# A change to a kernel

A Trainium2 kernel in raw Bass. Each change is traced through the code before it is run; then its result is given, and at the end why.

## The inputs

The reference program's inputs, by name, type and shape:

~~~text
x: float32 [96, 512]
src: int32 [1536]
dst: int32 [1536]
edge_type_2: int32 [1536]
edge_type_8: int32 [1536]
edge_weight: float32 [1536]
L0_gnn_Wq: float32 [512, 512]
L0_gnn_Wk: float32 [512, 512]
L0_gnn_Wv: float32 [512, 512]
L0_gnn_bq: float32 [512]
L0_gnn_bk: float32 [512]
L0_gnn_bv: float32 [512]
L1_gnn_basis1: float32 [30, 512, 512]
L1_gnn_att1: float32 [2, 30]
L1_gnn_gate_w1: float32 [2, 512, 1]
L1_gnn_root1: float32 [512, 512]
L1_gnn_bias1: float32 [512]
L1_gnn_basis2: float32 [30, 512, 512]
L1_gnn_att2: float32 [2, 30]
L1_gnn_gate_w2: float32 [2, 512, 1]
L1_gnn_root2: float32 [512, 512]
L1_gnn_bias2: float32 [512]
L2_gnn_W1: float32 [512, 1024]
L2_gnn_a_src1: float32 [4, 256]
L2_gnn_a_dst1: float32 [4, 256]
L2_gnn_b1: float32 [1024]
L2_gnn_W2: float32 [1024, 1024]
L2_gnn_a_src2: float32 [4, 256]
L2_gnn_a_dst2: float32 [4, 256]
L2_gnn_b2: float32 [1024]
L2_gnn_Wfc: float32 [1024, 512]
L2_gnn_bfc: float32 [512]
L3_gnn_basis0: float32 [4, 512, 512]
L3_gnn_comp0: float32 [8, 4]
L3_gnn_bias0: float32 [512]
L3_gnn_loop0: float32 [512, 512]
L3_gnn_basis1: float32 [4, 512, 512]
L3_gnn_comp1: float32 [8, 4]
L3_gnn_bias1: float32 [512]
L3_gnn_loop1: float32 [512, 512]
~~~

## The kernel

This version passes the check below.

~~~python
from contextlib import ExitStack
import concourse.bass as bass
from concourse import mybir
F32 = mybir.dt.float32
BF16 = mybir.dt.bfloat16
I32 = mybir.dt.int32
ALU = mybir.AluOpType
ACT = mybir.ActivationFunctionType
X = mybir.AxisListType.X
N = 96
D = 512
E = 1536
P = 128
EC = E // P
KC = D // P
HEADS, HD = 8, 64
NB, NR = 30, 2
BLOCKS = 4
BP = NB * BLOCKS
GROUPS, STEPS = 4, 4
TILE = BLOCKS * GROUPS * STEPS
TILES = D // TILE
HALVES = 2
SLOTS = 8
LOOP_TILES = SLOTS // HALVES
GH, GC = 4, 256
GD = GH * GC
ET, EB = 8, 4
EPS = 1e-5
ABSENT = -1e30
ROW_BV, ROW_L1B, ROW_B1, ROW_B2, ROW_BFC, ROW_L3B = 0, 1, 3, 5, 7, 8
ROWS = 10
def gnn_blocks(nc, io, out):
    with ExitStack() as ctx:
        def sb(name, shape, dt=F32):
            return ctx.enter_context(nc.sbuf_tensor(name, shape, dt))
        def sem(name):
            return ctx.enter_context(nc.semaphore(name))
        ring = sb("ring", [P, SLOTS, 8 * D])
        early = sb("early", [P, 8 * D])
        wv = early[:, 0:4 * D].rearrange("p (k f) -> p k f", k=KC)
        root1 = early[:, 4 * D:8 * D].rearrange("p (k f) -> p k f", k=KC)
        avec = early[0:N, :].rearrange("p (g f) -> p g f", g=4)
        late = sb("late", [P, KC * 5 * N + 128])
        root2 = late[:, 0:4 * D].rearrange("p (k f) -> p k f", k=KC)
        bvec = late[0:N, :].rearrange("p (g f) -> p g f", g=2)
        zT = late[:, 0:KC * 5 * N].rearrange("p (k f) -> p k f", k=KC)
        wqk = sb("wqk", [P, 2, KC, HD])
        mixed = sb("mixed", [N, NR, TILES * P])
        gat_h = mixed[:, 0, :]
        gat_o = mixed[:, 1, :]
        yT = sb("yT", [P, TILES, N])
        y_now = sb("y_now", [P, LOOP_TILES, N])
        w_sb = sb("w_sb", [P, 2, D])
        x = sb("x", [N, D])
        h = sb("h", [N, D])
        hT = sb("hT", [P, 8, N])
        v = yT[0:N].rearrange("p t n -> p (t n)")[:, 0:D]
        qk = y_now[0:HD, 0:2, :]
        ident = sb("ident", [P, P])
        iota = sb("iota", [P, N])
        ones = sb("ones", [N, N])
        uniform = sb("uniform", [N, N])
        rows = sb("rows", [ROWS, D])
        bqk = sb("bqk", [1, 2, HD])
        gate_rows = sb("gate_rows", [2 * NR, D])
        gateT = sb("gateT", [P, KC, 2 * NR])
        edge_i = sb("edge_i", [P, 4, EC], I32)
        edge_f = sb("edge_f", [P, 4, EC])
        weight = sb("weight", [P, EC])
        comp = sb("comp", [P, 2, ET * EB])
        att_rows = sb("att_rows", [2 * NR, NB])
        att_p = sb("att_p", [BP, 2 * NR])
        same_block = sb("same_block", [BP, BLOCKS])
        att_w = sb("att_w", [BP, 2, 160])
        edge_area = sb("edge_area", [P, 3 * EC * N // 2])
        hots = edge_area[:].bitcast(BF16).rearrange("p (a e n) -> p a e n", a=3, e=EC)
        src_hot, dst_hot, src_hot0 = hots[:, 0], hots[:, 1], hots[:, 2]
        src_c = sb("src_c", [P, 2, N])
        mix3 = sb("mix3", [N, 2, 5 * N])
        is_rel0 = sb("is_rel0", [P, EC])
        has_edge = sb("has_edge", [N, N])
        relT = sb("relT", [N, NR, N])
        gat_count = sb("gat_count", [N, N])
        absent = sb("absent", [N, N])
        is_type = sb("is_type", [P, EC, ET])
        typed = sb("typed", [P, EC, EB, ET])
        coef = sb("coef", [P, EC, 2, EB])
        work = sb("work", [P, 2, 2 * EB * N])
        score = work[0:N, 0, 0:GH * N].rearrange("p (g s) -> p g s", g=GH)
        score2 = work[0:N, 0, GH * N:2 * GH * N].rearrange("p (g s) -> p g s", g=GH)
        alphaT = work[0:N, 1, 0:GH * N].rearrange("p (g s) -> p g s", g=GH)
        dot_out = [work[0:N, 1, GH * N:GH * N + GC], typed[0:N].rearrange("p e b t -> p (e b t)")[:, 0:GC]]
        expand = work[0:2 * NR, 1, GH * N + GC:GH * N + GC + BP].rearrange("p (b k) -> p b k", b=NB)
        avec_rows = work[0:LOOP_TILES].rearrange("p a f -> p (a f)")[:, 2 * N:16 * N].rearrange(
            "p (i f) -> p i f", i=2)[:, :, 0:D]
        al = sb("al", [N, 2, GH])
        stat = sb("stat", [N, 32])
        z_exp = sb("z_exp", [N, NR])
        gate = sb("gate", [N, NR])
        bank = [ctx.enter_context(nc.psum_tensor(f"bank{i}", [P, D], F32)) for i in range(8)]
        W1 = ring[:, 0, :].rearrange("p (k f) -> p k f", k=4)
        W2 = ring[:, 1:3, :].rearrange("p s (k f) -> p (s k) f", k=4)
        Wfc = ring[:, 3, :].rearrange("p (k f) -> p k f", k=8)
        conv_w = [[ring[:, slot, c * 4 * D:(c + 1) * 4 * D].rearrange("p (k f) -> p k f", k=KC) for slot, c in at]
                  for at in (((4, 0), (4, 1), (5, 0), (5, 1), (6, 0)), ((7, 0), (7, 1), (0, 0), (0, 1), (6, 1)))]
        names = """x_in edges_in rel_in wqk_in wv_in bias_in bqk_in rows_in avec_in gate_in att_in etype_in weight_in comp_in
            root1_in root2_in w1_in w1b_in w2_in w2b_in wfc_in b0a_in b0b_in loops_in b1a_in b1b_in out_done
            ident_ready iota_ready consts_ready edges_float hots_ready hot0_ready
            half_free w_copied y_ready contracted
            counts_done rel_ready edge_mask gat_mask
            ln_stats ln_var ln_rstd ln_centred h_ready hT_done hT_ready low_done low_ready high_done high_ready
            qk_done qk_ready v_done v_ready scores_done masked max_ready exp_ready att_norm att_turned att_turned_ready
            attn_done x_ready
            expand_ready attp_done attp_ready block_ready attw_zero attw_ready gateT_done gateT_ready
            gates_done z_ready gate_p1 gate_ready mixed_zero mixed_ready yT_done yT_a yT_ready agg_started
            coef_steps coef_ready hot_c_ready hot_w_ready hot_w_used mix_ready
            avec_done avec_ready
            bvec_done bvec_ready proj_done src_dots dst_dots diag_ready e_done softmax_step s_masked s_exp
            gat_h_ready alpha_ready alpha_sum gat_rcp alpha_turned alphaT_ready
            gat_out gat_low_ready gat_h2_ready gat_h3_ready
            fc_done zT_done zT_dve zT_act conv_done result_ready""".split()
        s = {n: sem(n) for n in names}
        half_in = [sem(f"half_in{i}") for i in range(SLOTS)]
        block = ctx.enter_context(nc.Block())
        def row(ap):
            return ap.rearrange("(a f) -> a f", a=1)
        def chunked(w):
            return w.rearrange("(k p) f -> p k f", p=P)
        BN, MEAN, VAR, VAR_EPS, RSTD, NEG_MAX, EXP_SUM, EXP_RCP, NEG_HALF = 0, 6, 7, 10, 11, 8, 9, 12, 16
        GAT_MAX, GAT_SUM, GAT_RCP = 20, 24, 28
        def pick(r, of=ROWS):
            return ident[0:of, r:r + 1].broadcast_to([of, N])
        def rstd_pow(pool, n):
            pool.wait_ge(s["consts_ready"], 1)
            pool.wait_ge(s["ln_var"], n)
            nc.gpsimd.tensor_tensor(stat[:, RSTD:RSTD + 1], stat[:, VAR_EPS:VAR_EPS + 1],
                                    stat[:, NEG_HALF:NEG_HALF + 1], ALU.pow).then_inc(s["ln_rstd"], 1)
        def copy_low(act, g):
            act.wait_ge(s["low_done"], g + 1)
            nc.scalar.copy(hT[:, 0:4, :], bank[3][:, 0:4 * N].rearrange("p (k n) -> p k n", k=4)
                           ).then_inc(s["low_ready"], 1)
        def evacuate(engine, head):
            to = gat_o[:, head * GC:(head + 1) * GC]
            ps = (bank[4], bank[4], bank[4], bank[5])[head][0:N, head % 2 * GC:(head % 2 + 1) * GC]
            scale = stat[:, GAT_RCP + head:GAT_RCP + head + 1]
            if engine is nc.scalar:
                return engine.activation(to, ps, ACT.Relu, scale=scale)
            return engine.tensor_scalar(to, ps, scale, 0.0, ALU.mult, ALU.max)
        def edge_coefficients(dve):
            dve.wait_ge(s["etype_in"], 16)
            dve.wait_ge(s["comp_in"], 32)
            dve.wait_ge(s["weight_in"], 16)
            nc.vector.tensor_copy(edge_f[:, 3, :], edge_i[:, 3, :]).then_inc(s["coef_steps"], 1)
            dve.wait_ge(s["coef_steps"], 1)
            nc.vector.tensor_tensor(is_type[:], edge_f[:, 3, :].unsqueeze(2).broadcast_to([P, EC, ET]),
                                    iota[:, 0:ET].unsqueeze(1).broadcast_to([P, EC, ET]), ALU.is_equal
                                    ).then_inc(s["coef_steps"], 1)
            dve.wait_ge(s["coef_steps"], 2)
            for layer in range(2):
                nc.vector.tensor_tensor(
                    typed[:], is_type[:].unsqueeze(2).broadcast_to([P, EC, EB, ET]),
                    comp[:, layer, :].rearrange("p (t b) -> p b t", t=ET).unsqueeze(1).broadcast_to([P, EC, EB, ET]),
                    ALU.mult).then_inc(s["coef_steps"], 1)
                dve.wait_ge(s["coef_steps"], 3 + 2 * layer)
                nc.vector.tensor_reduce(coef[:, :, layer, :], typed[:], X, ALU.add).then_inc(s["coef_steps"], 1)
                dve.wait_ge(s["coef_steps"], 4 + 2 * layer)
            both = coef[:].rearrange("p e l b -> p e (l b)")
            nc.vector.tensor_tensor(both, both, weight[:].unsqueeze(2).broadcast_to([P, EC, 2 * EB]), ALU.mult
                                    ).then_inc(s["coef_ready"], 1)
        def gat_softmax(dve, g, half):
            n = 2 * g + half + 1
            heads = slice(2 * half, 2 * half + 2)
            sc, sc2 = score[:, heads, :], score2[:, heads, :]
            def step(ins, k):
                ins.then_inc(s["softmax_step"], 1)
                dve.wait_ge(s["softmax_step"], 4 * (n - 1) + k)
            def per_head(ap):
                return ap.unsqueeze(2).broadcast_to([N, 2, N])
            def every_head(ap):
                return ap.unsqueeze(1).broadcast_to([N, 2, N])
            def dots(side, done):
                for head in (2 * half, 2 * half + 1):
                    nc.vector.tensor_tensor_reduce(
                        out=dot_out[head % 2], in0=gat_bank(g, half)[0:N, head % 2 * GC:(head % 2 + 1) * GC],
                        in1=avec[:, 2 * g + side, head * GC:(head + 1) * GC], scale=1.0, scalar=0.0,
                        op0=ALU.mult, op1=ALU.add, accum_out=al[:, side, head:head + 1]).then_inc(s[done], 1)
            def sum_up(m):
                pair = slice(2 * ((m - 1) % 2), 2 * ((m - 1) % 2) + 2)
                cols = slice(pair.start, pair.stop)
                dve.wait_ge(s["alpha_ready"], m)
                nc.vector.tensor_reduce(stat[:, GAT_SUM + cols.start:GAT_SUM + cols.stop], score2[:, pair, :], X, ALU.add
                                        ).then_inc(s["alpha_sum"], 1)
                dve.wait_ge(s["alpha_sum"], m)
                nc.vector.reciprocal(stat[:, GAT_RCP + cols.start:GAT_RCP + cols.stop],
                                     stat[:, GAT_SUM + cols.start:GAT_SUM + cols.stop]).then_inc(s["gat_rcp"], 1)
            dve.wait_ge(s["avec_ready"], 8)
            dve.wait_ge(s["bvec_ready"], 4)
            dve.wait_ge(s["proj_done"], n)
            if n > 1:
                dve.wait_ge(s["dst_dots"], 2 * (n - 1))
            dots(0, "src_dots")
            dve.wait_ge(s["src_dots"], 2 * n)
            nc.vector.tensor_tensor(sc, every_head(ident[0:N, 0:N]), per_head(al[:, 0, heads]), ALU.mult
                                    ).then_inc(s["diag_ready"], 1)
            dots(1, "dst_dots")
            if half:
                sum_up(n - 1)
            dve.wait_ge(s["dst_dots"], 2 * n)
            dve.wait_ge(s["e_done"], n)
            step(nc.vector.tensor_tensor(sc, bank[5][0:N, 2 * half * N:(2 * half + 2) * N].rearrange("p (g n) -> p g n", g=2),
                                         per_head(al[:, 1, heads]), ALU.add), 1)
            step(nc.vector.scalar_tensor_tensor(out=sc2, in0=sc, scalar=0.2, in1=sc, op0=ALU.mult, op1=ALU.max), 2)
            step(nc.vector.tensor_tensor(sc, sc2, every_head(absent[:]), ALU.add), 3)
            gat_max = stat[:, GAT_MAX + heads.start:GAT_MAX + heads.stop]
            step(nc.vector.tensor_reduce(gat_max, sc, X, ALU.max), 4)
            nc.vector.tensor_tensor(sc, sc, per_head(gat_max), ALU.subtract).then_inc(s["s_masked"], 1)
            cols = slice(half * D, (half + 1) * D)
            nc.vector.tensor_tensor(gat_h[:, cols], gat_bank(g, half)[0:N, :], bvec[:, g, cols], ALU.add
                                    ).then_inc(s["gat_h_ready"], 1)
            dve.wait_ge(s["s_exp"], n)
            nc.vector.tensor_tensor(sc2, sc2, every_head(gat_count[:]), ALU.mult).then_inc(s["alpha_ready"], 1)
            if half:
                sum_up(n)
        def gat_bank(g, half):
            return bank[((0, 1), (7, 2))[g][half]]
        def basis_product(pe, layer, it, u, half):
            slot = HALVES * u + half
            pe.wait_ge(half_in[slot], it * 16 + (layer * TILES // LOOP_TILES + 1) * 16)
            for step in range(STEPS // HALVES):
                q = half * (STEPS // HALVES) + step
                for j in range(GROUPS):
                    c = (j * (STEPS // HALVES) + step) * D
                    mm = nc.tensor.matmul(bank[u % 2][32 * j:32 * j + 32, :],
                                          att_w[:, layer, q * 32:(q + 1) * 32], ring[0:BP, slot, c:c + D],
                                          start=(q == 0), stop=(q == STEPS - 1))
            mm.then_inc(s["half_free"], 1)
        def contract(pe, layer, it, u):
            mm_tile = it * LOOP_TILES + (layer * TILES + u + 1)
            pe.wait_ge(s["w_copied"], mm_tile)
            pe.wait_ge(s["y_ready"], mm_tile)
            nc.tensor.matmul(bank[2][0:N, :], y_now[:, u, :], w_sb[:, u % 2, :], start=False, stop=True,
                             skip_group_check=True).then_inc(s["contracted"], 1)
        def open_edge_mixes(pe):
            pe.wait_ge(s["yT_ready"], 2)
            for n in range(2):
                nc.tensor.matmul(bank[6 + n][0:N, 0:EB * N], ident[0:1, 1:N + 1],
                                 ones[0:1, :].unsqueeze(1).broadcast_to([1, EB, N]), start=True, stop=True,
                                 skip_group_check=True)
        def edge_mix(pe, c, b):
            pe.wait_ge(s["hot_c_ready"], c + 1)
            pe.wait_ge(s["hot_w_ready"], c + 1)
            for n in range(2):
                mm = nc.tensor.matmul(bank[6 + n][0:N, 0:EB * N], src_c[:, b, :],
                                      work[:, b, n * EB * N:(n + 1) * EB * N], start=False, stop=True,
                                      skip_group_check=True)
            mm.then_inc(s["hot_w_used"], 1)
        def gat_vector(pe, it, u):
            nc.tensor.matmul(bank[3 + u % 2][0:N, :],
                             pick(u, LOOP_TILES), avec_rows[:, bass.ds(it, 1), :], start=True, stop=True).then_inc(s["avec_done"], 1)
        def gat_biases(pe):
            pe.wait_ge(s["rows_in"], 16 * 5)
            for g in range(4):
                if g >= 2:
                    pe.wait_ge(s["bvec_ready"], g - 1)
                nc.tensor.matmul(bank[3 + g % 2][0:N, :], pick(ROW_B1 + g), rows[:], start=True, stop=True
                                 ).then_inc(s["bvec_done"], 1)
        def late_loads(sp):
            sp.dma_start(edge_i[:, 3, :], io["edge_type_8"].rearrange("(p c) -> p c", p=P)).then_inc(s["etype_in"], 16)
            sp.dma_start(weight[:], io["edge_weight"].rearrange("(p c) -> p c", p=P)).then_inc(s["weight_in"], 16)
            for layer in range(2):
                sp.dma_start(comp[:, layer, :], io[f"L3_gnn_comp{layer}"].rearrange("t b -> (t b)").partition_broadcast(P)
                              ).then_inc(s["comp_in"], 16)
            single = ((ROW_BFC, "L2_gnn_bfc"), (ROW_L3B, "L3_gnn_bias0"), (ROW_L3B + 1, "L3_gnn_bias1"))
            double = ((ROW_B1, io["L2_gnn_b1"]), (ROW_B2, io["L2_gnn_b2"]))
            for r, name in single:
                sp.dma_start(rows[r:r + 1, :], row(io[name])).then_inc(s["rows_in"], 16)
            for r, ap in double:
                sp.dma_start(rows[r:r + 2, :], ap.rearrange("(a f) -> a f", a=2)).then_inc(s["rows_in"], 16)
            sp.dma_start(root2, chunked(io["L1_gnn_root2"])).then_inc(s["root2_in"], 16)
        @block.sync
        def _(sp):
            sp.dma_start(x[:], io["x"]).then_inc(s["x_in"], 16)
            for n, w in enumerate((io["L0_gnn_Wq"], io["L0_gnn_Wk"])):
                sp.dma_start(wqk[:, n, :, :], chunked(w)[:, :, D - HD:D]).then_inc(s["wqk_in"], 16)
            for n, name in enumerate(("bq", "bk")):
                sp.dma_start(bqk[:, n, :], row(io[f"L0_gnn_{name}"])[:, D - HD:D]).then_inc(s["bqk_in"], 16)
            sp.dma_start(rows[ROW_BV:ROW_BV + 1, :], row(io["L0_gnn_bv"])).then_inc(s["bias_in"], 16)
            sp.dma_start(wv, chunked(io["L0_gnn_Wv"])).then_inc(s["wv_in"], 16)
            for r in range(2):
                sp.dma_start(rows[ROW_L1B + r:ROW_L1B + r + 1, :], row(io[f"L1_gnn_bias{r + 1}"])).then_inc(s["bias_in"], 16)
            sp.dma_start(root1, chunked(io["L1_gnn_root1"])).then_inc(s["root1_in"], 16)
            for layer, basis in enumerate((io["L1_gnn_basis1"], io["L1_gnn_basis2"])):
                if layer:
                    late_loads(sp)
                view = basis.rearrange("b (t k j h q) o -> t h b k j (q o)", t=TILES, k=BLOCKS, j=GROUPS, h=HALVES)
                with sp.Fori(0, TILES // LOOP_TILES) as it:
                    for slot in range(SLOTS):
                        sp.wait_ge(s["half_free"], it * SLOTS + (layer * TILES * HALVES + slot + 1))
                        tile = view[bass.ds(it * LOOP_TILES + slot // HALVES, 1), slot % HALVES]
                        sp.dma_start(ring[0:BP, slot, :].rearrange("p (j f) -> p j f", j=GROUPS),
                                     tile.rearrange("t b k j f -> (t b) k j f")).then_inc(half_in[slot], 16)
            def slot_free(slot):
                sp.wait_ge(s["half_free"], 2 * TILES * HALVES + slot + 1)
            w1, w2 = chunked(io["L2_gnn_W1"]), chunked(io["L2_gnn_W2"])
            slot_free(0)
            sp.dma_start(W1[:, :, 0:D], w1[:, :, 0:D]).then_inc(s["w1_in"], 16)
            sp.dma_start(W1[:, :, D:GD], w1[:, :, D:GD]).then_inc(s["w1b_in"], 16)
            slot_free(1)
            sp.dma_start(W2[:, 0:4, :], w2[:, 0:4, :]).then_inc(s["w2_in"], 16)
            slot_free(2)
            sp.dma_start(W2[:, 4:8, :], w2[:, 4:8, :]).then_inc(s["w2b_in"], 16)
            slot_free(3)
            sp.dma_start(Wfc, chunked(io["L2_gnn_Wfc"])).then_inc(s["wfc_in"], 16)
            def bases(to, basis, b):
                return sp.dma_start(to, basis[b:b + 2].rearrange("b (k p) f -> p (b k) f", p=P))
            slot_free(4)
            bases(ring[:, 4, :].rearrange("p (c f) -> p c f", c=8), io["L3_gnn_basis0"], 0).then_inc(s["b0a_in"], 16)
            slot_free(5)
            bases(ring[:, 5, :].rearrange("p (c f) -> p c f", c=8), io["L3_gnn_basis0"], 2).then_inc(s["b0b_in"], 16)
            slot_free(6)
            sp.dma_start(conv_w[0][4], chunked(io["L3_gnn_loop0"])).then_inc(s["loops_in"], 16)
            sp.dma_start(conv_w[1][4], chunked(io["L3_gnn_loop1"])).then_inc(s["loops_in"], 16)
            slot_free(7)
            bases(ring[:, 7, :].rearrange("p (c f) -> p c f", c=8), io["L3_gnn_basis1"], 0).then_inc(s["b1a_in"], 16)
            sp.wait_ge(s["proj_done"], 2)
            bases(ring[:, 0, :].rearrange("p (c f) -> p c f", c=8), io["L3_gnn_basis1"], 2).then_inc(s["b1b_in"], 16)
            sp.wait_ge(s["result_ready"], 1)
            sp.dma_start(out, x[:]).then_inc(s["out_done"], 16)
            sp.wait_ge(s["out_done"], 16)
        @block.gpsimd
        def _(pool):
            nc.gpsimd.memset(stat[0:1, 13:14], 0.0).then_inc(s["half_free"], SLOTS)
            nc.gpsimd.memset(stat[0:1, 14:15], 0.0).then_inc(s["contracted"], LOOP_TILES)
            nc.gpsimd.memset(stat[0:1, 15:16], 0.0).then_inc(s["hot_w_used"], 2)
            nc.gpsimd.iota(iota[:], [[1, N]], base=0, channel_multiplier=0,
                           allow_small_or_imprecise_dtypes=True).then_inc(s["iota_ready"], 1)
            nc.gpsimd.memset(ident[:], 0.0).then_inc(s["ident_ready"], 1)
            pool.wait_ge(s["ident_ready"], 1)
            nc.gpsimd.affine_select(out=ident[:], in_=ident[:], compare_op=ALU.not_equal, fill=1.0, base=0,
                                    pattern=[[-1, P]], channel_multiplier=1).then_inc(s["ident_ready"], 1)
            nc.gpsimd.memset(stat[:, NEG_HALF:NEG_HALF + 1], -0.5).then_inc(s["consts_ready"], 1)
            nc.gpsimd.memset(ones[:], 1.0).then_inc(s["consts_ready"], 1)
            nc.gpsimd.memset(uniform[:], 1.0 / N).then_inc(s["consts_ready"], 1)
            rstd_pow(pool, 1)
            nc.gpsimd.memset(mixed[:], 0.0).then_inc(s["mixed_zero"], 1)
            rstd_pow(pool, 2)
            pool.wait_ge(s["coef_ready"], 1)
            pool.wait_ge(s["avec_done"], 8)
            with pool.Fori(0, EC // 2) as it:
                for b in range(2):
                    pool.wait_ge(s["hot_w_used"], it * 2 + (b + 1))
                    nc.gpsimd.tensor_copy(src_c[:, b:b + 1, :], src_hot[:, bass.ds(it * 2 + b, 1), :]
                                          ).then_inc(s["hot_c_ready"], 1)
                    nc.gpsimd.tensor_tensor(
                        work[:, b, :].rearrange("p (c n) -> p c n", n=N),
                        dst_hot[:, bass.ds(it * 2 + b, 1), :].broadcast_to([P, 2 * EB, N]),
                        coef[:, bass.ds(it * 2 + b, 1), :, :].rearrange("p e l b -> p (e l b)").unsqueeze(2)
                        .broadcast_to([P, 2 * EB, N]),
                        ALU.mult).then_inc(s["hot_w_ready"], 1)
            rstd_pow(pool, 3)
            rstd_pow(pool, 4)
        @block.scalar
        def _(act):
            for n, name in enumerate(("src", "dst")):
                act.dma_start(edge_i[:, n, :], io[name].rearrange("(p c) -> p c", p=P)).then_inc(s["edges_in"], 16)
            act.dma_start(edge_i[:, 2, :], io["edge_type_2"].rearrange("(p c) -> p c", p=P)).then_inc(s["rel_in"], 16)
            for layer in range(2):
                act.dma_start(att_rows[layer * NR:(layer + 1) * NR, :], io[f"L1_gnn_att{layer + 1}"]
                              ).then_inc(s["att_in"], 16)
                act.dma_start(gate_rows[layer * NR:(layer + 1) * NR, :],
                              io[f"L1_gnn_gate_w{layer + 1}"].rearrange("r f a -> r (f a)")).then_inc(s["gate_in"], 16)
            for n, name in enumerate(("a_src1", "a_dst1", "a_src2", "a_dst2")):
                act.dma_start(avec_rows[n % 2 * 2:n % 2 * 2 + 2, n // 2, :],
                              io[f"L2_gnn_{name}"].rearrange("g c -> (g c)").rearrange("(a f) -> a f", a=2)
                              ).then_inc(s["avec_in"], 16)
            act.wait_ge(s["qk_done"], 1)
            nc.scalar.copy(qk, bank[5][0:HD, 0:2 * N].rearrange("p (a n) -> p a n", a=2)).then_inc(s["qk_ready"], 1)
            act.wait_ge(s["v_done"], 1)
            nc.scalar.copy(v, bank[6][0:N, :]).then_inc(s["v_ready"], 1)
            act.wait_ge(s["max_ready"], 1)
            nc.scalar.activation(score[:, 1, :], score[:, 0, :], ACT.Exp, bias=stat[:, NEG_MAX:NEG_MAX + 1],
                                 accum_out=stat[:, EXP_SUM:EXP_SUM + 1]).then_inc(s["exp_ready"], 1)
            for layer in range(2):
                act.wait_ge(s["gates_done"], layer + 1)
                nc.scalar.activation(z_exp[:], bank[4][0:N, 0:NR], ACT.Exp, scale=-1.0).then_inc(s["z_ready"], 1)
                act.wait_ge(s["yT_done"], 2 * layer + 1)
                if layer:
                    act.wait_ge(s["y_ready"], TILES)
                nc.scalar.copy(yT[:, 0:4, :], bank[5][:, 0:4 * N].rearrange("p (t n) -> p t n", t=4)
                               ).then_inc(s["yT_a"], 1)
                if layer:
                    for g in range(4):
                        act.wait_ge(s["bvec_done"], g + 1)
                        nc.scalar.copy(bvec[:, g // 2, (g % 2) * D:(g % 2 + 1) * D], bank[3 + g % 2][0:N, :]
                                       ).then_inc(s["bvec_ready"], 1)
                with act.Fori(0, TILES // LOOP_TILES) as it:
                    for u in range(LOOP_TILES):
                        act.wait_ge(s["half_free"], it * SLOTS + (SLOTS + HALVES * (layer * TILES + u + 1)))
                        nc.scalar.copy(w_sb[:, u % 2, :], bank[u % 2][:]).then_inc(s["w_copied"], 1)
                        if layer == 0:
                            act.wait_ge(s["avec_done"], it * LOOP_TILES + (u + 1))
                            nc.scalar.copy(early[0:N, :].rearrange("p (g f) -> p g f", g=8)
                                           [:, bass.ds(it * LOOP_TILES + u, 1), :],
                                           bank[3 + u % 2][0:N, :].unsqueeze(1)).then_inc(s["avec_ready"], 1)
            for g in range(2):
                for half in range(2):
                    n = 2 * g + half + 1
                    heads = slice(2 * half, 2 * half + 2)
                    act.wait_ge(s["s_masked"], n)
                    nc.scalar.activation(score2[:, heads, :], score[:, heads, :], ACT.Exp).then_inc(s["s_exp"], 1)
                    if half:
                        copy_low(act, g)
                    act.wait_ge(s["alpha_turned"], n)
                    nc.scalar.copy(alphaT[:, heads, :],
                                   bank[6][0:N, 2 * half * N:(2 * half + 2) * N].rearrange("p (g n) -> p g n", g=2)
                                   ).then_inc(s["alphaT_ready"], 1)
                    act.wait_ge(s["gat_rcp"], n)
                    if half == 0:
                        act.wait_ge(s["gat_out"], 3 * g + 1)
                        for head in (0, 1):
                            evacuate(nc.scalar, head).then_inc(s["gat_low_ready"], 1)
                    else:
                        act.wait_ge(s["gat_out"], 3 * g + 3)
                        evacuate(nc.scalar, 3).then_inc(s["gat_h3_ready"], 1)
            for layer in range(2):
                for k in (1, 3):
                    act.wait_ge(s["zT_done"], layer * KC + k + 1)
                    nc.scalar.copy(zT[:, k, :], bank[3 + k][:, 0:5 * N]).then_inc(s["zT_act"], 1)
        @block.vector
        def _(dve):
            def layer_norm(n):
                nc.vector.bn_stats(stat[:, BN:BN + 6], x[:]).then_inc(s["ln_stats"], 1)
                dve.wait_ge(s["ln_stats"], 2 * n - 1)
                nc.vector.bn_aggr(stat[:, MEAN:MEAN + 2], stat[:, BN:BN + 6]).then_inc(s["ln_stats"], 1)
                dve.wait_ge(s["ln_stats"], 2 * n)
                nc.vector.tensor_scalar(stat[:, VAR_EPS:VAR_EPS + 1], stat[:, VAR:VAR + 1], EPS, None, ALU.add
                                        ).then_inc(s["ln_var"], 1)
                nc.vector.tensor_scalar(h[:], x[:], stat[:, MEAN:MEAN + 1], 0.0, ALU.subtract, ALU.max
                                        ).then_inc(s["ln_centred"], 1)
                dve.wait_ge(s["ln_centred"], n)
                dve.wait_ge(s["ln_rstd"], n)
                nc.vector.tensor_scalar(h[:], h[:], stat[:, RSTD:RSTD + 1], None, ALU.mult).then_inc(s["h_ready"], 1)
            def copy_hT(n):
                dve.wait_ge(s["hT_done"], n)
                nc.vector.tensor_copy(hT[:, 0:4, :], bank[3][:, 0:4 * N].rearrange("p (k n) -> p k n", k=4)
                                      ).then_inc(s["hT_ready"], 1)
            dve.wait_ge(s["x_in"], 16)
            layer_norm(1)
            dve.wait_ge(s["edges_in"], 32)
            nc.vector.tensor_copy(edge_f[:, 0:2, :], edge_i[:, 0:2, :]).then_inc(s["edges_float"], 1)
            dve.wait_ge(s["rel_in"], 16)
            nc.vector.tensor_copy(edge_f[:, 2, :], edge_i[:, 2, :]).then_inc(s["edges_float"], 1)
            dve.wait_ge(s["edges_float"], 2)
            nc.vector.tensor_scalar(is_rel0[:], edge_f[:, 2, :], 0.0, None, ALU.is_equal).then_inc(s["edges_float"], 1)
            dve.wait_ge(s["iota_ready"], 1)
            every_node = iota[:].unsqueeze(1).broadcast_to([P, EC, N])
            for n, hot in enumerate((src_hot, dst_hot)):
                nc.vector.tensor_tensor(hot, edge_f[:, n, :].unsqueeze(2).broadcast_to([P, EC, N]), every_node,
                                        ALU.is_equal).then_inc(s["hots_ready"], 1)
            dve.wait_ge(s["edges_float"], 3)
            dve.wait_ge(s["hots_ready"], 2)
            nc.vector.tensor_tensor(src_hot0, src_hot, is_rel0[:].unsqueeze(2).broadcast_to([P, EC, N]),
                                    ALU.mult).then_inc(s["hot0_ready"], 1)
            dve.wait_ge(s["ident_ready"], 2)
            nc.vector.tensor_reduce(same_block[:], ident[0:BP, 0:BP].rearrange("p (b k) -> p k b", k=BLOCKS), X, ALU.add
                                    ).then_inc(s["block_ready"], 1)
            nc.vector.memset(att_w[:], 0.0).then_inc(s["attw_zero"], 1)
            copy_hT(1)
            dve.wait_ge(s["counts_done"], 1)
            nc.vector.tensor_scalar(has_edge[:], bank[4][0:N, 0:N], 0.0, None, ALU.is_gt).then_inc(s["edge_mask"], 1)
            nc.vector.tensor_copy(relT[:, 0, :], bank[4][0:N, 2 * N:3 * N]).then_inc(s["rel_ready"], 1)
            nc.vector.tensor_tensor(gat_count[:], bank[4][0:N, N:2 * N], ident[0:N, 0:N], ALU.add
                                    ).then_inc(s["gat_mask"], 1)
            dve.wait_ge(s["rel_ready"], 1)
            nc.vector.tensor_tensor(relT[:, 1, :], bank[4][0:N, N:2 * N], relT[:, 0, :], ALU.subtract
                                    ).then_inc(s["rel_ready"], 1)
            dve.wait_ge(s["gat_mask"], 1)
            nc.vector.tensor_scalar(absent[:], gat_count[:], 0.0, ABSENT, ALU.is_equal, ALU.mult
                                    ).then_inc(s["gat_mask"], 1)
            dve.wait_ge(s["att_in"], 32)
            nc.vector.tensor_copy(expand, att_rows[:].unsqueeze(2).broadcast_to([2 * NR, NB, BLOCKS])
                                  ).then_inc(s["expand_ready"], 1)
            dve.wait_ge(s["scores_done"], 1)
            dve.wait_ge(s["edge_mask"], 1)
            nc.vector.scalar_tensor_tensor(out=score[:, 0, :], in0=bank[7][0:N, 0:N], scalar=float(HD) ** -0.5,
                                           in1=has_edge[:], op0=ALU.mult, op1=ALU.mult).then_inc(s["masked"], 1)
            dve.wait_ge(s["masked"], 1)
            nc.vector.tensor_reduce(stat[:, NEG_MAX:NEG_MAX + 1], score[:, 0, :], X, ALU.max, negate=True
                                    ).then_inc(s["max_ready"], 1)
            dve.wait_ge(s["exp_ready"], 1)
            nc.vector.reciprocal(stat[:, EXP_RCP:EXP_RCP + 1], stat[:, EXP_SUM:EXP_SUM + 1]).then_inc(s["masked"], 1)
            dve.wait_ge(s["masked"], 2)
            nc.vector.tensor_scalar(score[:, 1, :], score[:, 1, :], stat[:, EXP_RCP:EXP_RCP + 1], None, ALU.mult
                                    ).then_inc(s["att_norm"], 1)
            dve.wait_ge(s["att_turned"], 1)
            nc.vector.tensor_copy(alphaT[:, 0, :], bank[3][0:N, 0:N]).then_inc(s["att_turned_ready"], 1)
            dve.wait_ge(s["attn_done"], 1)
            nc.vector.tensor_tensor(x[:], x[:], bank[5][0:N, :], ALU.add).then_inc(s["x_ready"], 1)
            dve.wait_ge(s["x_ready"], 1)
            layer_norm(2)
            dve.wait_ge(s["attp_done"], 1)
            nc.vector.tensor_copy(att_p[:], bank[7][0:BP, 0:2 * NR]).then_inc(s["attp_ready"], 1)
            dve.wait_ge(s["attp_ready"], 1)
            dve.wait_ge(s["block_ready"], 1)
            dve.wait_ge(s["attw_zero"], 1)
            for layer in range(2):
                for r in range(NR):
                    nc.vector.tensor_scalar(
                        att_w[:, layer, :].rearrange("p (q c) -> p q c", q=STEPS)[:, :, 4 * r:4 * r + 4],
                        same_block[:].unsqueeze(1).broadcast_to([BP, STEPS, BLOCKS]),
                        att_p[:, layer * NR + r:layer * NR + r + 1], None, ALU.mult).then_inc(s["attw_ready"], 1)
            dve.wait_ge(s["gateT_done"], 1)
            nc.vector.tensor_copy(gateT[:], bank[6][:, 0:KC * 2 * NR].rearrange("p (k g) -> p k g", k=KC)
                                  ).then_inc(s["gateT_ready"], 1)
            for layer in range(2):
                copy_hT(2 + layer)
                dve.wait_ge(s["z_ready"], layer + 1)
                nc.vector.tensor_scalar(gate[:], z_exp[:], 1.0, None, ALU.add).then_inc(s["gate_p1"], 1)
                dve.wait_ge(s["gate_p1"], layer + 1)
                nc.vector.reciprocal(gate[:], gate[:]).then_inc(s["gate_ready"], 1)
                dve.wait_ge(s["gate_ready"], layer + 1)
                dve.wait_ge(s["mixed_zero"], 1)
                for r in range(NR):
                    nc.vector.tensor_scalar(
                        mixed[:, r, :].rearrange("p (t s r k) -> p t s r k", t=TILES, r=NR, k=BLOCKS)[:, :, :, r, :],
                        h[:].rearrange("p (t k s) -> p t s k", t=TILES, k=BLOCKS),
                        gate[:, r:r + 1], None, ALU.mult).then_inc(s["mixed_ready"], 1)
                dve.wait_ge(s["yT_done"], 2 * layer + 2)
                nc.vector.tensor_copy(yT[:, 4:8, :], bank[6][:, 0:4 * N].rearrange("p (t n) -> p t n", t=4)
                                      ).then_inc(s["yT_ready"], 1)
                if layer:
                    edge_coefficients(dve)
                dve.wait_ge(s["yT_a"], layer + 1)
                dve.wait_ge(s["yT_ready"], layer + 1)
                with dve.Fori(0, TILES // LOOP_TILES) as it:
                    for u in range(LOOP_TILES):
                        dve.wait_ge(s["contracted"], it * LOOP_TILES + (layer * TILES + u + 1))
                        nc.vector.tensor_copy(y_now[:, u:u + 1, :], yT[:, bass.ds(it * LOOP_TILES + u, 1), :]
                                              ).then_inc(s["y_ready"], 1)
                dve.wait_ge(s["contracted"], LOOP_TILES + (layer + 1) * TILES)
                if layer == 0:
                    nc.vector.tensor_scalar(h[:], bank[2][0:N, :], 0.0, None, ALU.max).then_inc(s["h_ready"], 1)
                else:
                    nc.vector.tensor_tensor(x[:], x[:], bank[2][0:N, :], ALU.add).then_inc(s["x_ready"], 1)
                    dve.wait_ge(s["x_ready"], 2)
                    layer_norm(3)
            for g in range(2):
                if g == 0:
                    copy_hT(4)
                    for n in range(2):
                        dve.wait_ge(s["hot_w_used"], 2 + EC)
                        nc.vector.tensor_copy(mix3[:, n, 0:EB * N], bank[6 + n][0:N, 0:EB * N]).then_inc(s["mix_ready"], 1)
                        nc.vector.tensor_copy(mix3[:, n, EB * N:], ident[0:N, 0:N]).then_inc(s["mix_ready"], 1)
                for half in range(2):
                    gat_softmax(dve, g, half)
                dve.wait_ge(s["gat_rcp"], 2 * g + 2)
                dve.wait_ge(s["gat_out"], 3 * g + 2)
                evacuate(nc.vector, 2).then_inc(s["gat_h2_ready"], 1)
                dve.wait_ge(s["high_done"], g + 1)
                nc.vector.tensor_copy(hT[:, 4:8, :], bank[3][:, 0:4 * N].rearrange("p (k n) -> p k n", k=4)
                                      ).then_inc(s["high_ready"], 1)
            dve.wait_ge(s["fc_done"], 1)
            nc.vector.tensor_tensor(x[:], x[:], bank[0][0:N, :], ALU.add).then_inc(s["x_ready"], 1)
            dve.wait_ge(s["x_ready"], 3)
            layer_norm(4)
            for layer in range(2):
                for k in (0, 2):
                    dve.wait_ge(s["zT_done"], layer * KC + k + 1)
                    nc.vector.tensor_copy(zT[:, k, :], bank[3 + k][:, 0:5 * N]).then_inc(s["zT_dve"], 1)
                dve.wait_ge(s["conv_done"], layer + 1)
                if layer == 0:
                    nc.vector.tensor_scalar(h[:], bank[7][0:N, :], 0.0, None, ALU.max).then_inc(s["h_ready"], 1)
                else:
                    nc.vector.tensor_tensor(x[:], x[:], bank[2][0:N, :], ALU.add).then_inc(s["result_ready"], 1)
        @block.tensor
        def _(pe):
            def transposes(source, n, to, done):
                for k in range(4):
                    c = (n + k) * P
                    mm = nc.tensor.transpose(to[:, k * N:(k + 1) * N], source[:, c:c + P], ident[0:N, 0:N])
                mm.then_inc(s[done], 1)
            pe.wait_ge(s["ident_ready"], 2)
            pe.wait_ge(s["h_ready"], 1)
            transposes(h, 0, bank[3], "hT_done")
            pe.wait_ge(s["hT_ready"], 1)
            pe.wait_ge(s["wqk_in"], 32)
            pe.wait_ge(s["bqk_in"], 32)
            pe.wait_ge(s["consts_ready"], 3)
            for n in range(2):
                q_ps = bank[5][0:HD, n * N:(n + 1) * N]
                nc.tensor.matmul(q_ps, bqk[:, n, :], ones[0:1, :], start=True, stop=False)
                for k in range(KC):
                    mm = nc.tensor.matmul(q_ps, wqk[:, n, k, :], hT[:, k, :], start=False, stop=(k == KC - 1))
            mm.then_inc(s["qk_done"], 1)
            pe.wait_ge(s["hots_ready"], 2)
            pe.wait_ge(s["hot0_ready"], 1)
            for n, (left, right) in enumerate(((src_hot, dst_hot), (dst_hot, src_hot), (dst_hot, src_hot0))):
                for c in range(EC):
                    mm = nc.tensor.matmul(bank[4][0:N, n * N:(n + 1) * N], left[:, c, :], right[:, c, :],
                                          start=(c == 0), stop=(c == EC - 1))
            mm.then_inc(s["counts_done"], 1)
            pe.wait_ge(s["qk_ready"], 1)
            nc.tensor.matmul(bank[7][0:N, 0:N], qk[:, 0, :], qk[:, 1, :], start=True, stop=True).then_inc(s["scores_done"], 1)
            pe.wait_ge(s["bias_in"], 48)
            nc.tensor.matmul(bank[6][0:N, :], ones[0:1, :], rows[0:1, :], start=True, stop=False)
            pe.wait_ge(s["wv_in"], 16)
            for k in range(KC):
                mm = nc.tensor.matmul(bank[6][0:N, :], hT[:, k, :], wv[:, k, :], start=False, stop=(k == KC - 1))
            mm.then_inc(s["v_done"], 1)
            pe.wait_ge(s["v_ready"], 1)
            pe.wait_ge(s["gate_in"], 32)
            for k in range(KC):
                mm = nc.tensor.transpose(bank[6][:, k * 2 * NR:(k + 1) * 2 * NR], gate_rows[:, k * P:(k + 1) * P],
                                         ident[0:2 * NR, 0:2 * NR])
            mm.then_inc(s["gateT_done"], 1)
            pe.wait_ge(s["att_norm"], 1)
            nc.tensor.transpose(bank[3][0:N, 0:N], score[:, 1, :], ident[0:N, 0:N]).then_inc(s["att_turned"], 1)
            pe.wait_ge(s["expand_ready"], 1)
            nc.tensor.transpose(bank[7][0:BP, 0:2 * NR], expand.rearrange("p b k -> p (b k)"),
                                ident[0:2 * NR, 0:2 * NR]).then_inc(s["attp_done"], 1)
            pe.wait_ge(s["att_turned_ready"], 1)
            nc.tensor.matmul(bank[5][0:N, 0:D - HD], uniform[:], v[:, 0:D - HD], start=True, stop=True)
            nc.tensor.matmul(bank[5][0:N, D - HD:D], alphaT[:, 0, :], v[:, D - HD:D], start=True, stop=True
                             ).then_inc(s["attn_done"], 1)
            for layer in range(2):
                pe.wait_ge(s["h_ready"], 2 + layer)
                transposes(h, 0, bank[3], "hT_done")
                pe.wait_ge(s["hT_ready"], 2 + layer)
                pe.wait_ge(s["gateT_ready"], 1)
                pe.wait_ge(s["gat_mask"], 2)
                for k in range(KC):
                    mm = nc.tensor.matmul(bank[4][0:N, 0:NR], hT[:, k, :], gateT[:, k, layer * NR:(layer + 1) * NR],
                                          start=(k == 0), stop=(k == KC - 1))
                mm.then_inc(s["gates_done"], 1)
                pe.wait_ge(s["bias_in"], 48)
                nc.tensor.matmul(bank[2][0:N, :], pick(ROW_L1B + layer, ROW_B1), rows[0:ROW_B1, :], start=True, stop=True,
                                 skip_group_check=True)
                pe.wait_ge(s[f"root{layer + 1}_in"], 16)
                root = (root1, root2)[layer]
                for k in range(KC):
                    nc.tensor.matmul(bank[2][0:N, :], hT[:, k, :], root[:, k, :], start=False, stop=True,
                                     skip_group_check=True)
                pe.wait_ge(s["mixed_ready"], 2 * (layer + 1))
                pe.wait_ge(s["rel_ready"], 2)
                for t in range(TILES):
                    y_ps = bank[5 + t // 4][:, (t % 4) * N:(t % 4 + 1) * N]
                    for r in range(NR):
                        mm = nc.tensor.matmul(y_ps, mixed[:, r, t * P:(t + 1) * P], relT[:, r, :],
                                              start=(r == 0), stop=(r == NR - 1))
                    if t % 4 == 3:
                        mm.then_inc(s["yT_done"], 1)
                pe.wait_ge(s["attw_ready"], 4)
                if layer == 0:
                    pe.wait_ge(s["avec_in"], 64)
                else:
                    gat_biases(pe)
                    open_edge_mixes(pe)
                rounds = TILES // LOOP_TILES
                with pe.Fori(0, rounds) as it:
                    for u in range(LOOP_TILES):
                        basis_product(pe, layer, it, u, 0)
                        if u:
                            contract(pe, layer, it, u - 1)
                        if layer == 0:
                            gat_vector(pe, it, u)
                        else:
                            for n in range(EC // rounds * u // LOOP_TILES, EC // rounds * (u + 1) // LOOP_TILES):
                                edge_mix(pe, it * (EC // rounds) + n, n % 2)
                        basis_product(pe, layer, it, u, 1)
                    contract(pe, layer, it, LOOP_TILES - 1)
                if layer == 0:
                    pe.wait_ge(s["avec_ready"], 8)
            def proj(g, half, ks, first, last):
                W = (W1, W2)[g]
                for k in ks:
                    mm = nc.tensor.matmul(gat_bank(g, half)[0:N, :], hT[:, k, :], W[:, k, half * D:(half + 1) * D],
                                          start=(k == first), stop=(k == last))
                if ks[-1] == last:
                    mm.then_inc(s["proj_done"], 1)
            def fc(ks):
                for k in ks:
                    mm = nc.tensor.matmul(bank[0][0:N, :], hT[:, k, :], Wfc[:, k, :], start=False, stop=(k == 7))
                if ks[-1] == 7:
                    mm.then_inc(s["fc_done"], 1)
            def source_scores(g, half):
                n = 2 * g + half + 1
                pe.wait_ge(s["diag_ready"], n)
                nc.tensor.matmul(bank[5][0:N, 2 * half * N:(2 * half + 2) * N], ones[:],
                                 score[:, 2 * half:2 * half + 2, :].rearrange("p g n -> p (g n)"),
                                 start=True, stop=True).then_inc(s["e_done"], 1)
            def turn_weights(g, half):
                pe.wait_ge(s["alpha_ready"], 2 * g + half + 1)
                for head in (2 * half, 2 * half + 1):
                    mm = nc.tensor.transpose(bank[6][0:N, head * N:(head + 1) * N], score2[:, head, :], ident[0:N, 0:N])
                mm.then_inc(s["alpha_turned"], 1)
            def weigh(g, half):
                pe.wait_ge(s["alphaT_ready"], 2 * g + half + 1)
                pe.wait_ge(s["gat_h_ready"], 2 * g + half + 1)
                if half:
                    pe.wait_ge(s["gat_low_ready"], 2 * (g + 1))
                for head in (2 * half, 2 * half + 1):
                    ps = (bank[4], bank[4], bank[4], bank[5])[head]
                    mm = nc.tensor.matmul(ps[0:N, head % 2 * GC:(head % 2 + 1) * GC], alphaT[:, head, :],
                                          gat_h[:, head * GC:(head + 1) * GC], start=True, stop=True)
                    if head:
                        mm.then_inc(s["gat_out"], 1)
            pe.wait_ge(s["h_ready"], 4)
            transposes(h, 0, bank[3], "hT_done")
            pe.wait_ge(s["hT_ready"], 4)
            pe.wait_ge(s["w1_in"], 16)
            proj(0, 0, range(0, 4), 0, 3)
            pe.wait_ge(s["w1b_in"], 16)
            proj(0, 1, range(0, 2), 0, 3)
            source_scores(0, 0)
            proj(0, 1, range(2, 4), 0, 3)
            for g in range(2):
                turn_weights(g, 0)
                source_scores(g, 1)
                weigh(g, 0)
                pe.wait_ge(s["gat_low_ready"], 2 * (g + 1))
                transposes(gat_o, 0, bank[3], "low_done")
                if g:
                    nc.tensor.matmul(bank[0][0:N, :], pick(ROW_BFC), rows[:], start=True, stop=False)
                turn_weights(g, 1)
                pe.wait_ge(s["low_ready"], g + 1)
                if g == 0:
                    pe.wait_ge(s["w2_in"], 16)
                    pe.wait_ge(s["mix_ready"], 4)
                    proj(1, 0, range(0, 1), 0, 7)
                else:
                    pe.wait_ge(s["wfc_in"], 16)
                    fc(range(0, 1))
                weigh(g, 1)
                if g == 0:
                    proj(1, 0, range(1, 4), 0, 7)
                else:
                    fc(range(1, 4))
                pe.wait_ge(s["gat_h2_ready"], g + 1)
                pe.wait_ge(s["gat_h3_ready"], g + 1)
                transposes(gat_o, 4, bank[3], "high_done")
                pe.wait_ge(s["high_ready"], g + 1)
                if g == 0:
                    pe.wait_ge(s["w2b_in"], 16)
                    proj(1, 0, range(4, 8), 0, 7)
                    proj(1, 1, range(0, 4), 0, 7)
                    source_scores(1, 0)
                    proj(1, 1, range(4, 8), 0, 7)
                else:
                    fc(range(4, 8))
            for layer in range(2):
                ps = (bank[7], bank[2])[layer]
                nc.tensor.matmul(ps[0:N, :], pick(ROW_L3B + layer), rows[:], start=True, stop=False)
                pe.wait_ge(s["h_ready"], 5 + layer)
                pe.wait_ge(s["mix_ready"], 4)
                for k in range(KC):
                    nc.tensor.matmul(bank[3 + k][:, 0:5 * N], h[:, k * P:(k + 1) * P], mix3[:, layer, :],
                                     start=True, stop=True).then_inc(s["zT_done"], 1)
                for name in (("b0a_in", "b0b_in"), ("b1a_in", "b1b_in"))[layer]:
                    pe.wait_ge(s[name], 16)
                pe.wait_ge(s["loops_in"], 32)
                for k in range(KC):
                    pe.wait_ge(s[("zT_dve", "zT_act")[k % 2]], 2 * layer + k // 2 + 1)
                    for b in range(EB + 1):
                        mm = nc.tensor.matmul(ps[0:N, :], zT[:, k, b * N:(b + 1) * N], conv_w[layer][b][:, k, :],
                                              start=False, stop=(k == KC - 1 and b == EB))
                mm.then_inc(s["conv_done"], 1)
_OUTS = [((N, D), "float32")]
def kernel(**inputs):
    import numpy as _np
    import concourse.bacc as _bacc
    from concourse import mybir as _mybir
    from concourse.bass_utils import run_bass_kernel_spmd as _run
    nc = _bacc.Bacc("TRN2", target_bir_lowering=False, num_devices=1)
    arrays, io = {}, {}
    for name in inputs:
        a = _np.ascontiguousarray(inputs[name])
        arrays[f"in_{name}_dram"] = a
        io[name] = nc.dram_tensor(f"in_{name}_dram", a.shape, _mybir.dt.from_np(a.dtype), kind="ExternalInput").ap()
    shape, dtype = _OUTS[0]
    result = nc.dram_tensor("out_0_dram", shape, _mybir.dt.from_np(_np.dtype(dtype)), kind="ExternalOutput").ap()
    gnn_blocks(nc, io, result)
    r = _run(nc, [arrays], core_ids=[0])
    return r.results[0]["out_0_dram"]
~~~

## The check

Each version is built for the chip and then run in the instruction-level simulator with its race detector on. The run must end, and the outputs must be finite and agree with the reference within bounds. A version can fail by a data race, a semaphore race, a deadlock, NaN or inf, wrong values, a read of memory that it has not written, or a refusal by the build. The simulator fills memory that was never written with NaN and refuses most reads of bytes that still belong to an earlier tile.

## Change 1, to the kernel above

~~~diff
--- before.py
+++ after.py
@@ -258,13 +258,17 @@
         def gat_vector(pe, it, u):
             nc.tensor.matmul(bank[3 + u % 2][0:N, :],
                              pick(u, LOOP_TILES), avec_rows[:, bass.ds(it, 1), :], start=True, stop=True).then_inc(s["avec_done"], 1)
-        def gat_biases(pe):
-            pe.wait_ge(s["rows_in"], 16 * 5)
-            for g in range(4):
+        def gat_biases(pe, gs):
+            for g in gs:
                 if g >= 2:
                     pe.wait_ge(s["bvec_ready"], g - 1)
-                nc.tensor.matmul(bank[3 + g % 2][0:N, :], pick(ROW_B1 + g), rows[:], start=True, stop=True
+                nc.tensor.matmul(bank[4 + g % 2][0:N, :], pick(ROW_B1 + g), rows[:], start=True, stop=True
                                  ).then_inc(s["bvec_done"], 1)
+        def biases_out(act, gs):
+            for g in gs:
+                act.wait_ge(s["bvec_done"], g + 1)
+                nc.scalar.copy(bvec[:, g // 2, (g % 2) * D:(g % 2 + 1) * D], bank[4 + g % 2][0:N, :]
+                               ).then_inc(s["bvec_ready"], 1)
         def late_loads(sp):
             sp.dma_start(edge_i[:, 3, :], io["edge_type_8"].rearrange("(p c) -> p c", p=P)).then_inc(s["etype_in"], 16)
             sp.dma_start(weight[:], io["edge_weight"].rearrange("(p c) -> p c", p=P)).then_inc(s["weight_in"], 16)
@@ -390,10 +394,7 @@
                 nc.scalar.copy(yT[:, 0:4, :], bank[5][:, 0:4 * N].rearrange("p (t n) -> p t n", t=4)
                                ).then_inc(s["yT_a"], 1)
                 if layer:
-                    for g in range(4):
-                        act.wait_ge(s["bvec_done"], g + 1)
-                        nc.scalar.copy(bvec[:, g // 2, (g % 2) * D:(g % 2 + 1) * D], bank[3 + g % 2][0:N, :]
-                                       ).then_inc(s["bvec_ready"], 1)
+                    biases_out(act, range(0, 2))
                 with act.Fori(0, TILES // LOOP_TILES) as it:
                     for u in range(LOOP_TILES):
                         act.wait_ge(s["half_free"], it * SLOTS + (SLOTS + HALVES * (layer * TILES + u + 1)))
@@ -403,6 +404,7 @@
                             nc.scalar.copy(early[0:N, :].rearrange("p (g f) -> p g f", g=8)
                                            [:, bass.ds(it * LOOP_TILES + u, 1), :],
                                            bank[3 + u % 2][0:N, :].unsqueeze(1)).then_inc(s["avec_ready"], 1)
+            biases_out(act, range(2, 4))
             for g in range(2):
                 for half in range(2):
                     n = 2 * g + half + 1
@@ -654,9 +656,11 @@
                 if layer == 0:
                     pe.wait_ge(s["avec_in"], 64)
                 else:
-                    gat_biases(pe)
+                    pe.wait_ge(s["rows_in"], 16 * 5)
+                    gat_biases(pe, range(0, 2))
                     open_edge_mixes(pe)
                 rounds = TILES // LOOP_TILES
+                mixes = ((0,), (1, 2), (3,), (4,))
                 with pe.Fori(0, rounds) as it:
                     for u in range(LOOP_TILES):
                         basis_product(pe, layer, it, u, 0)
@@ -665,10 +669,12 @@
                         if layer == 0:
                             gat_vector(pe, it, u)
                         else:
-                            for n in range(EC // rounds * u // LOOP_TILES, EC // rounds * (u + 1) // LOOP_TILES):
+                            for n in mixes[u]:
                                 edge_mix(pe, it * (EC // rounds) + n, n % 2)
                         basis_product(pe, layer, it, u, 1)
                     contract(pe, layer, it, LOOP_TILES - 1)
+                    if layer:
+                        edge_mix(pe, it * (EC // rounds) + EC // rounds - 1, 1)
                 if layer == 0:
                     pe.wait_ge(s["avec_ready"], 8)
             def proj(g, half, ks, first, last):
@@ -705,6 +711,7 @@
                                           gat_h[:, head * GC:(head + 1) * GC], start=True, stop=True)
                     if head:
                         mm.then_inc(s["gat_out"], 1)
+            gat_biases(pe, range(2, 4))
             pe.wait_ge(s["h_ready"], 4)
             transposes(h, 0, bank[3], "hT_done")
             pe.wait_ge(s["hT_ready"], 4)
@@ -712,6 +719,7 @@
             proj(0, 0, range(0, 4), 0, 3)
             pe.wait_ge(s["w1b_in"], 16)
             proj(0, 1, range(0, 2), 0, 3)
+            pe.wait_ge(s["bvec_ready"], 4)
             source_scores(0, 0)
             proj(0, 1, range(2, 4), 0, 3)
             for g in range(2):
~~~

### Trace

1. The hunks, in order.
- `gat_biases(pe, gs)`: the wait on `rows_in` leaves the helper, the range becomes an argument, and the output bank changes from `bank[3 + g % 2]` to `bank[4 + g % 2]`. It touches PSUM banks 4 and 5, `bvec_done` and `bvec_ready`.
- `biases_out(act, gs)`: new, the former ACT copies, now reading banks 4 and 5 into `bvec`.
- ACT, layer 1: copies for g = 0, 1 before the loop, and for g = 2, 3 after both loops.
- PE, layer 1: `rows_in` wait inline, biases 0 and 1 before `open_edge_mixes`.
- PE loop: the mixes come from the tuple `((0,), (1, 2), (3,), (4,))`, and one more `edge_mix` follows the last `contract`.
- PE after the loops: biases 2 and 3, then the `h_ready` wait; `bvec_ready` 4 is awaited before `source_scores(0, 0)`.

2. Constants. TILE = 4*4*4 = 64, TILES = 8, LOOP_TILES = 4, `rounds` = 2, EC = 12, so each round has 6 mixes. The old ranges for u = 0..3 were {0}, {1, 2}, {3}, {4, 5}. The new tuple gives {0}, {1, 2}, {3}, {4}, and the sixth is `it*6 + 5` with b = 1. All 12 chunks run in order: 0..5, then 6..11.

3. Could moving mix 5 starve the Pool loop or alter buffer parity? Pool fills b = 0, 1 alternately and waits `hot_w_used` at `it*2 + (b+1)`. The semaphore starts at 2. Chunk 5 is in Pool trip 2 with b = 1, which matches the argument 1, and chunk 11 likewise. PE waits `hot_c_ready` and `hot_w_ready` at c+1, that is 6 and 12. Pool needs `hot_w_used` of 6 before chunk 5 is filled, given by chunk 3's mix. No cycle arises. In the second round chunk 6 follows chunk 5 on PE as before.

4. Does the later last mix collide with DVE's reader? DVE reads banks 6 and 7 only after `dve.wait_ge(s["hot_w_used"], 2 + EC)`, i.e. 14, which needs all 12 mixes. `work` is reused by `score` writes only after that wait as well. This closes. The reads of `contracted` are for bank 2 only, so `layer_norm(3)` beginning before mix 11 touches `x`, `h` and `stat`, not `work`.

5. Bank 4 under bias g = 0. Its prior content is the gate logits of layer 1. ACT reads it in `nc.scalar.activation(z_exp[:], bank[4][0:N, 0:NR], ...)`, incrementing `z_ready` to 2. DVE awaits that, produces `gate`, then the `mixed_ready` increments, and PE waits `mixed_ready` 4 before the yT products. The bias is later in PE's order. Bank 4 is closed by that chain.

6. Bank 5 under bias g = 1. Its prior content is y_ps for t = 0..3: `bank[5 + t // 4]`, columns 0:384 on 128 partitions. ACT reads it with `nc.scalar.copy(yT[:, 0:4, :], bank[5][:, 0:4 * N]...)`, incrementing `yT_a` to 2. Does anything make PE hold bias 1 until that copy ends?

7. PE's sequence in layer 1 after t = 3: `mm.then_inc(s["yT_done"], 1)` takes it to 3, then t = 4..7 into bank 6 takes it to 4, then `pe.wait_ge(s["attw_ready"], 4)` (satisfied since layer 0), then `pe.wait_ge(s["rows_in"], 80)`, then g = 0 into bank 4, then g = 1 into `bank[5][0:N, :]`. The wait on `bvec_ready` applies only when g >= 2. `yT_a` is awaited by DVE alone. `open_edge_mixes` waits `yT_ready` 2, but that counts DVE's bank 6 copy, and it stands after the biases.

8. Could an indirect path exist? `rows_in` is raised by SP DMAs in `late_loads`, issued after SP's layer 0 loop; none of those lines waits for ACT's layer 1 copy. `mixed_ready` 4 depends on `z_ready` 2, which ACT raises before the yT copy. ACT waits `yT_done` 3 and `y_ready` 8 ahead of the copy; those order earlier PE and DVE work before the copy, never the copy before bias 1. So no edge runs from the ACT read to the PE write.

9. Overlap is real: bias 1 writes partitions 0..95, columns 0..511 of bank 5, and the copy reads partitions 0..127, columns 0..383. The Trainium skill's page "PSUM — Partial Sum Buffer" says that two engines on one bank and quadrant at once raise a collision, with no arbitration by the hardware. PE needs t = 4..7 (8 small matmuls) and one bias matmul between `yT_done` 3 and the write, while ACT's copy streams 384 columns, so the windows can also truly coincide. In the old code the second bank was 4 and the first 3; bank 3 was covered by `hT_ready` 3, so bank 5 was untouched there.

10. Later bias pair. g = 2 goes to bank 4 behind `bvec_ready` 1 and g = 3 to bank 5 behind `bvec_ready` 2, each the count of the copy that emptied that bank. ACT waits `bvec_done` 3 and 4, then copies; the total reaches 4. PE waits `bvec_ready` 4 before `source_scores(0, 0)` writes bank 5, and `weigh` writes bank 4 later still. DVE waits `bvec_ready` 4 before reading `bvec`. The pair closes.

11. Could the split deadlock? ACT reaches `biases_out(act, range(2, 4))` after its layer 1 loop, which needs `half_free` from PE's loop only. PE issues biases 2 and 3 with no wait on later ACT work. `bvec` in `late` overwrites `root2`, whose PE reads precede bias 0, and `bvec_done` carries that order. The `rows_in` wait precedes both bias pairs on PE. No hang appears.

12. Weighing. The loop schedule, second bias pair and waits hold. The first pair leaves the bank 5 write unordered with ACT's yT copy. It is a missing edge on every schedule, so a race detector should report it before any value comparison; wrong values in yT would be its consequence. The forecast is a data race on bank 5.

Verdict before the run: it fails with a data race (chance of passing: 4 in 100).

### Result

The version failed with a data race.

~~~text
PsumBankConflict: PSUM bank conflict (core 0): Activation READ(bank5) and the earlier PE WRITE(bank5) both use PSUM bank 5, partitions 0-31, and nothing orders them: the earlier instruction is PE instruction #268 and engine Activation is only synchronized with PE instructions through #258.
Prior Instruction I-1178 :  PE Matmult out=[dt.float32@bank5_set:[[512, 96], [1, 512]]] in=[dt.float32@rows_set:[[512, 10], [1, 512]], dt.float32@ident_set+4:[[128, 10], [0, 96]]] start_tensor_calc=True stop_tensor_calc=True tile_size=(32, 128) tile_position=(0, 0)  update:S[bvec_done]++1
Current Instruction I-435 : ACT TensorCopy wait:S[y_ready]>=8 out=[dt.float32@yT_set:[[768, 128], [1, 384]]] in=[dt.float32@bank5_set:[[512, 128], [1, 384]]]  update:S[yT_a]++1
~~~

## Trying a fix

Step 7 found it: I-1178, PE #268, reads `ident_set+4`, the pick for g = 1, and writes bank5; I-435 is ACT's `yT_a` copy, ordered behind PE only through #258. PE needs `yT_a` at 2 before the first pair; the later pair already waits.

~~~diff
--- before.py
+++ after.py
@@ -658,4 +658,5 @@
                 else:
                     pe.wait_ge(s["rows_in"], 16 * 5)
+                    pe.wait_ge(s["yT_a"], 2)
                     gat_biases(pe, range(0, 2))
                     open_edge_mixes(pe)
~~~

`yT_a` reaches 2 only when ACT's layer 1 copy has emptied bank 5, so bias 1 must follow it. ACT needs `yT_done` 3, raised earlier by PE, and `y_ready` 8, complete after layer 0, so no cycle arises. Only ACT increments `yT_a`, and layer 1 is its last use. The remaining risk is a second fault in the moved mix or the late bias pair; their waits were recounted and hold. Chance of passing: 93 in 100.

The patched version passed the check.

The run confirms the cause and the cure in the simulator; the patched version was not run on a chip. `pe.wait_ge(s["yT_a"], 2)` orders bias 1 after ACT's copy and keeps the split bias pairs and the moved mix. It also holds bias 0, whose bank 4 was already free, so bias 0 can no longer overlap the copy; a wait just before g = 1, which was not run, would allow it.

## Why change 1 failed

The rule that decides the case is the skill page's on PSUM: accesses of two engines to one bank and quadrant must be ordered by a wait. Before the change, biases 0 and 1 used banks 3 and 4. PE's `hT_ready` 3 covered bank 3, and the `z_ready` to `mixed_ready` chain covered bank 4. On a chip (not run) bias 1 could overwrite partitions 0..95 before the copy reads them, or raise `PSUM_COLLISION`.

The trace in hindsight. The forecast of the failure was right; steps 6 to 8 decided it. Three side remarks are false as written. Step 4 says "DVE reads banks 6 and 7 only after" the `hot_w_used` wait; that holds for the edge mixes, but DVE reads both banks earlier for other values, such as bank 6 for yT. Step 4 also says "The reads of `contracted` are for bank 2 only"; DVE's loop also waits on `contracted` before it refills `y_now`. Step 11 says ACT's loop "needs `half_free` from PE's loop only"; the first 8 counts come from a Pool memset. None of them alters the verdict. The patched version keeps the moved sixth mix and the split bias pairs, so the simulator accepts both, which agrees with what steps 3, 4, 10 and 11 conclude; that run settles nothing about the chip. The trace named no second fault, and the run showed none.

To carry over. When a PSUM output moves to another bank, name that bank's last access by another engine and find the wait, direct or through a chain of waits, that holds the writer until that access has completed. A wait on a neighbouring bank's copy by another engine that has not itself waited for that access, as `yT_ready` is here, does not cover it.
